# A change to a kernel

A Trainium2 kernel in raw Bass. Each change is traced through the code before it is run; then its result is given, and at the end why.

## The inputs

From the reference program:

~~~python
kernel_name = 'mk_prb_d2_jaxref_r8_c255a3'
~~~

The reference program's inputs, by name, type and shape:

~~~text
L0_attn_hidden_states: float32 [2, 1024, 256]
L0_attn_Wq: float32 [256, 256]
L0_attn_Wk: float32 [256, 256]
L0_attn_Wv: float32 [256, 256]
L0_attn_Wo: float32 [256, 256]
L0_attn_bank_weights: float32 [16, 4]
L0_attn_memories: float32 [4, 16, 16, 16]
L0_attn_memory_norms: float32 [4, 16, 16]
L0_ffn_w_gating: float32 [2, 256, 1024]
L0_ffn_w_linear: float32 [1024, 256]
L1_attn_wq: float32 [256, 3072]
L1_attn_wkv_a: float32 [256, 128]
L1_attn_wkv_b: float32 [64, 4096]
L1_attn_wo: float32 [2048, 256]
L1_attn_kv_norm_w: float32 [64]
L1_ffn_W_router: float32 [256, 8]
L1_ffn_W_gate: float32 [256, 688]
L1_ffn_W_up: float32 [256, 688]
L1_ffn_W_down: float32 [688, 256]
L1_ffn_sA_gate: float32 [256, 8]
L1_ffn_sB_gate: float32 [8, 688]
L1_ffn_sA_up: float32 [256, 8]
L1_ffn_sB_up: float32 [8, 688]
L1_ffn_sA_down: float32 [688, 8]
L1_ffn_sB_down: float32 [8, 256]
L1_ffn_A_gate: float32 [8, 256, 8]
L1_ffn_B_gate: float32 [8, 8, 688]
L1_ffn_A_up: float32 [8, 256, 8]
L1_ffn_B_up: float32 [8, 8, 688]
L1_ffn_A_down: float32 [8, 688, 8]
L1_ffn_B_down: float32 [8, 8, 256]
L1_ffn_expert_bias: float32 [8]
~~~

## The kernel

This version passes the check below. Parts that the changes do not touch are left out, as marked.

~~~python
import concourse.bass as bass
from concourse import mybir
from contextlib import ExitStack
B, T, D = 2, 1024, 256
H0, D0, NB = 16, 16, 4
HID = 1024
H, NOPE, ROPE, VD, KVR = 16, 128, 64, 128, 64
E, RANK, DFF = 8, 8, 688
CH = 512
NC = T // CH
TPC = CH // 128
KD = D // 128
FM = [(m * 128, min(128, DFF - m * 128)) for m in range((DFF + 127) // 128)]
NM = len(FM)
FULL, REST = FM[-1]
UP = FULL + 64
GUP = UP + DFF
# ... lines 18 to 30 left out
def fused_two_layers(nc, x_in, const_in, wq0_in, wo0_in, mem_in, mnorm_in, mrow_in, bw_in, bwself_in,
# ... lines 32 to 36 left out
    with ctx:
        def sb(name, shape, dt=fp32):
            return ctx.enter_context(nc.sbuf_tensor(name, shape, dt))
        def sem(name):
            return ctx.enter_context(nc.semaphore(name))
        xg = sb("xg", [128, NC, TPC, D])
# ... lines 43 to 74 left out
        WDH = sb("WDH", [128, NM, D], bf16)
        WDL = sb("WDL", [128, NM, D], bf16)
        BGH = sb("BGH", [128, DFF], bf16)
        BGL = sb("BGL", [128, DFF], bf16)
        ADH = sb("ADH", [128, NM, 64], bf16)
        ADL = sb("ADL", [128, NM, 64], bf16)
        BRH = sb("BRH", [128, 128], bf16)
        BRL = sb("BRL", [128, 128], bf16)
        BDH = sb("BDH", [128, D], bf16)
# ... lines 84 to 102 left out
        class Cut:
            def __init__(self):
                self.at = 0
            def take(self, words, dt=fp32):
                a = arena[:, self.at:self.at + words]
                self.at += words
                assert self.at <= ARENA, self.at
                return a if dt == fp32 else a.bitcast(dt)
        cut = Cut()
        r_gu = cut.take(KD * 2 * DFF).rearrange("p (k g d) -> p k g d", k=KD, g=2)
        r_wd = cut.take(NM * D).rearrange("p (m d) -> p m d", m=NM)
        r_lora = cut.take(DFF + D)
        r_bgu = cut.take(DFF)
        r_ad = cut.take(NM * 64).rearrange("p (m d) -> p m d", m=NM)
        r_bd = cut.take(D)
        r_kva = cut.take(KD * 128).rearrange("p (k d) -> p k d", k=KD)
        r_wkT = cut.take(H * 64).rearrange("p (h d) -> p h d", h=H)
        assert cut.at <= H * CH
# ... lines 121 to 123 left out
        maxm = arena[:, cut.at:cut.at + CH].bitcast(bf16).rearrange("p (a t c) -> p a t c", a=2, t=TPC)
# ... lines 125 to 132 left out
        cut.at = H * CH
        ex = cut.take(KD * CH).rearrange("p (k n) -> p k n", k=KD)
        sig = cut.take(KD * CH).rearrange("p (k n) -> p k n", k=KD)
        r_wq0 = arena[:, cut.at:cut.at + KD * D].rearrange("p (k d) -> p k d", k=KD)
# ... lines 137 to 140 left out
        r_wg = arena[:, cut.at:cut.at + 2 * KD * HID].rearrange("p (k g d) -> p k g d", k=KD, g=2)
# ... lines 142 to 145 left out
        r_wl = arena[:, cut.at:cut.at + 8 * D].rearrange("p (k d) -> p k d", k=8)
# ... lines 147 to 150 left out
        l0_low = cut.at
# ... lines 152 to 175 left out
        HH = cut.take(NM * CH // 2, bf16).rearrange("p (m n) -> p m n", m=NM)
        HL = cut.take(NM * CH // 2, bf16).rearrange("p (m n) -> p m n", m=NM)
# ... lines 178 to 182 left out
        assert cut.at <= l0_low
        ps = ctx.enter_context(nc.psum_tensor("ps", [128, 8, 512], fp32))
# ... lines 185 to 187 left out
            return ps[:, bank:bank + 2, :].rearrange("p b (t d) -> p (b t) d", t=2)
        loads = ["ident", "const", "small", "wq0", "l0", "wg", "wl", "lora", "gu", "wd", "tail", "kva", "wq", "late"]
        ld = {n: sem("loaded_" + n) for n in loads}
        x_loaded = [sem(f"x_loaded{c}") for c in range(NC)]
        sums_ready = sem("sums_ready")
        wq0_split = sem("wq0_split")
        gates_quantised = sem("gates_quantised")
        prep_mm = sem("prep_mm")
        prep_sum = sem("prep_sum")
# ... lines 197 to 202 stand in the diff
        wqr_hi = sem("wqr_hi")
        g_hi = sem("g_hi")
        g_lo = sem("g_lo")
        prep_dve = sem("prep_dve")
        prep_act = sem("prep_act")
        half_set = sem("half_set")
        pads_set = sem("pads_set")
        link = sem("dve_link")
        names = """var_ready rstd_ready xn_ready xT_ready xnT_ready xhigh_ready xlow_ready xq8_ready xsplit_ready q_ready norm_read e_ready sig_ready
        gu_ready gate_copied up_copied sq_ready inner_ready tanh_ready act8_ready norm_ready r_ready rbc_ready sn_ready comb_done
        combT_ready y0_ready y1_ready fb_ready ra_ready th_ready kvc_ready kvs_ready kss_ready knr_ready ktok_ready
        kT_ready kth_ready ktl_ready xaw_ready xawT_ready zh_ready zl_ready m_ready tt_ready hf_ready hh_ready hs_ready
# ... lines 215 to 219 left out
        S = {n: sem(n) for n in names}
        stored = sem("stored")
# ... lines 222 to 226 left out
        def unit_columns(c, u):
            return slice(min(at for _, _, at in UNITS[c][u]), CH)
# ... lines 229 to 238 left out
        def score_bank(c, u):
            return 2 + u % RING if c else (2, 4, 5)[u]
        def weight_buffer(c, par, u):
            return u % RING if c else 3 * par + u
        def turned_bank(n, pair):
            if isinstance(pair, int) and pair == H // 2 - 1:
                return 1 if n < B * NC - 1 else 3
            return 7 if n % NC else 3
        GU, WD, WQ, G = 0, 4, 4 + NM // 2, 8 + NM // 2
# ... lines 248 to 254 stand in the diff
            return (2, 0, 4)[m % 3]
        def rows_of(m):
            return 128 if m < NM - 1 else 64
        def projection_columns(g):
            return [(slice(0, DFF), slice(0, DFF))] if g == 0 else \
                [(slice(UP + REST, GUP), slice(0, FULL)), (slice(UP, UP + REST), slice(FULL, DFF))]
        def output_bank(n, t):
            return (0, 1, 4, 5)[t] if n == B * NC - 1 else t % 2
        def turned_rows(i, g):
# ... lines 264 to 266 left out
        def token_half(g):
            return slice(g * CH // 2, (g + 1) * CH // 2)
        def query_step(i):
            return i // TPC, i % TPC
        def first_unit(i, units):
            return [i - 7] if 0 <= i - 7 < units else []
        def row(c):
            return slice(c * CH, (c + 1) * CH)
        @block.sync
        def _(sp):
            def load(dst, src, name):
                sp.dma_start(dst, src).then_inc(ld[name], 16)
# ... lines 279 to 290 left out
            load(r_wd[:, 0:NM - 1, :], wd_in[0:(NM - 1) * 128, :].rearrange("(m p) n -> p m n", p=128), "wd")
            load(r_wd[0:FM[-1][1], NM - 1, :], wd_in[(NM - 1) * 128:DFF, :], "wd")
            load(r_kva, wkva_in.rearrange("(k p) n -> p k n", p=128), "tail")
            load(r_bgu, bgu_in, "tail")
            load(r_ad[:, 0:NM - 1, :], ad_in[0:(NM - 1) * 128, :].rearrange("(m p) n -> p m n", p=128), "tail")
            load(r_ad[0:FM[-1][1], NM - 1, :], ad_in[(NM - 1) * 128:DFF, :], "tail")
            load(r_bd[0:64, :], bd_in, "tail")
# ... lines 298 to 307 left out
            for b in range(B):
                for c in range(NC):
                    sp.wait_ge(S["out_added"], (b * NC + c + 1) * TPC)
                    sp.dma_start(out_rows(b, c), xg[:, c]).then_inc(stored, 16)
                    if b + 1 < B:
                        sp.wait_ge(stored, 16 * (b * NC + c + 1))
                        sp.dma_start(xg[:, c], x_rows(b + 1, c)).then_inc(x_loaded[c], 16)
            sp.wait_ge(stored, 16 * B * NC)
        @block.gpsimd
        def _(pool):
            nc.gpsimd.memset(nhalf[:, :], -0.5).then_inc(half_set, 1)
            for part in (GUH[:, :, DFF:UP], GUL[:, :, DFF:UP], BRH[:, :], BRL[:, :], BDL[:, :],
                         WDH[:, NM - 1, :], WDL[:, NM - 1, :], ADH[:, NM - 1, :], ADL[:, NM - 1, :]):
                nc.gpsimd.memset(part, 0.0).then_inc(pads_set, 1)
            pool.wait_ge(half_set, 1)
            def row_scales(n, l):
                for g in range(2):
                    ts = slice(2 * g, 2 * g + 2)
                    pool.wait_ge(S["var_ready"], (n * 2 + l) * 2 + g + 1)
                    nc.gpsimd.tensor_tensor(rstd[:, ts], ve[:, ts], nhalf[:, ts], ALU.pow) \
                        .then_inc(S["rstd_ready"], 1)
            def split_small():
                w = FM[-1][1]
                pairs = [(KVH[:, :, :], KVL[:, :, :], r_kva), (BGH[:, :], BGL[:, :], r_bgu),
                         (ADH[:, 0:NM - 1, :], ADL[:, 0:NM - 1, :], r_ad[:, 0:NM - 1, :]),
                         (ADH[0:w, NM - 1, :], ADL[0:w, NM - 1, :], r_ad[0:w, NM - 1, :]),
                         (BDH[0:64, :], BDL[0:64, :], r_bd[0:64, :])]
# ... lines 335 to 339 left out
                for high, low, full in pairs:
                    nc.gpsimd.tensor_tensor(low, full, high, ALU.subtract).then_inc(prep_small, 1)
            def prep_low(i):
                pool.wait_ge(prep_hi, i + 1)
                if i < WD:
                    k, g = i // 2, i % 2
                    for dst, src_cols in projection_columns(g):
                        last = nc.gpsimd.tensor_tensor(GUL[:, k, dst], r_gu[:, k, g, src_cols], GUH[:, k, dst],
                                                       ALU.subtract)
                    last.then_inc(prep_lo, 1)
                else:
                    for m, w in wd_blocks(i - WD):
                        last = nc.gpsimd.tensor_tensor(WDL[0:w, m, :], r_wd[0:w, m, :], WDH[0:w, m, :], ALU.subtract)
                    last.then_inc(prep_lo, 1)
            pool.wait_ge(ld["wq0"], 16)
            nc.gpsimd.tensor_copy(wq0H[:, :, :], r_wq0).then_inc(wq0_split, 1)
            row_scales(0, 0)
            pool.wait_ge(wq0_split, 1)
            nc.gpsimd.tensor_tensor(wq0L[:, :, :], r_wq0, wq0H[:, :, :], ALU.subtract).then_inc(wq0_split, 1)
            split_small()
            for i in range(WQ):
                prep_low(i)
            for n in range(B * NC):
                row_scales(n, 1)
                pool.wait_ge(S["kss_ready"], n + 1)
                nc.gpsimd.tensor_tensor(knr, kss, nhalf[:, :], ALU.pow).then_inc(S["knr_ready"], 1)
                b, c = n // NC, n % NC
# ... lines 367 to 369 left out
                def diagonal_max(h, par):
                    if c:
                        pool.wait_ge(S["nm_ready"], b * H + h + 1)
                        m = nm[:, :]
                    else:
                        pool.wait_ge(S["max_ready"], jn(h, NJ - 1) + 1)
                        m = pm[:, par, 0:TPC]
                    if not (isinstance(h, int) and h < 2):
                        pool.wait_ge(S["st_ready"], unit_number(b, c, h, 0) - len(UNITS[c]))
                    elif n and isinstance(h, int):
                        pool.wait_ge(S["st_ready"], unit_number(b, c, 0, 0))
                    nc.gpsimd.tensor_tensor(maxd[:, par], identb[:, :].unsqueeze(1).broadcast_to([128, TPC, 128]),
                                            m.unsqueeze(2).broadcast_to([128, TPC, 128]), ALU.mult) \
                        .then_inc(S["maxd_ready"], 1)
                    if not (isinstance(h, int) and h == 0):
                        joined_max(h, par)
# ... lines 386 to 392 left out
                def context(h, par, pairs=None):
                    i = n * H + h
                    if pairs is not None:
# ... lines 396 to 399 left out
                        .then_inc(S["ctok_ready"], 1)
                def step(h, par, pairs=None):
                    if c:
                        context(h - 1, 1 - par, pairs)
                        diagonal_max(h + 1, 1 - par)
                    else:
                        diagonal_max(h + 1, 1 - par)
                        context(h - 1, 1 - par, pairs)
                for i in range(16):
                    u, (q, t) = n * 16 + i, query_step(i)
# ... lines 410 to 416 stand in the diff
                        .then_inc(S["qc_ready"], 1)
                    pool.wait_ge(S["qc_ready"], u + 1)
# ... lines 419 to 429 stand in the diff
                    step(hp * 2 + 1, 1, pairs=hp)
                step(H - 2, 0)
                context(H - 2, 0, H // 2 - 1)
                context(H - 1, 1)
        @block.scalar
        def _(act):
            def load(dst, src, name):
                act.dma_start(dst, src).then_inc(ld[name], 16)
            load(bw[:, :], bw_in, "small")
            load(mrow[:, :], mrow_in, "small")
# ... lines 440 to 446 left out
            def prep_high(i):
                if i < WQ:
                    act.wait_ge(prep_sum, i + 1)
                if i < WD:
                    k, g = i // 2, i % 2
                    for dst, src_cols in projection_columns(g):
                        ins = nc.scalar.copy(GUH[:, k, dst], r_gu[:, k, g, src_cols])
                    ins.then_inc(prep_hi, 1)
                elif i < WQ:
                    for m, w in wd_blocks(i - WD):
                        if m == NM - 1:
# ... lines 458 to 461 left out
                elif i < G:
                    k, hh = (i - WQ) // 2, (i - WQ) % 2
# ... lines 464 to 467 left out
                else:
                    j = i - G
# ... lines 470 to 483 left out
            def layer0(n, last_context=None):
# ... lines 485 to 506 left out
                def prep(*units):
                    if n == 0:
                        for i in units:
# ... lines 510 to 522 left out
                prep(WD, WD + 1)
                tanh(2)
                tanh(3)
                prep(WD + 2, WQ, WQ + 1)
# ... lines 527 to 530 left out
                prep(WQ + 2, WQ + 3)
            def layer1(n):
                b, c = n // NC, n % NC
# ... lines 534 to 538 left out
                nc.scalar.copy(kvs, ps[:, 6, :].rearrange("p (t c) -> p t c", t=TPC)).then_inc(S["kvs_ready"], 1)
                act.wait_ge(S["xawT_ready"], n + 1)
                nc.scalar.copy(ZH, ps[:, 7, :]).then_inc(S["zh_ready"], 1)
                def gate_tanh(m):
                    i, w = n * NM + m, rows_of(m)
                    act.wait_ge(S["m_ready"], i + 1)
                    if m >= 2:
                        act.wait_ge(S["hf_ready"], i - 1)
                    nc.scalar.activation(tt[0:w, m % 2], ps[0:w, gate_bank(m), :], ACT.Tanh, scale=0.5) \
                        .then_inc(S["tt_ready"], 1)
                def hidden_high(m):
                    w = rows_of(m)
                    act.wait_ge(S["hf_ready"], n * NM + m + 1)
                    nc.scalar.copy(HH[0:w, m], hf[0:w, m % 2]).then_inc(S["hh_ready"], 1)
# ... lines 553 to 558 left out
                for m in range(2, NM):
                    gate_tanh(m)
                    hidden_high(m)
                    if n == 0:
                        if m < 4:
                            rope_high(m - 2)
                        prep_high(G + m - 2)
# ... lines 566 to 608 left out
                def step(h, par, pair=None, first=False):
                    for u in range(NU):
                        if c and u == 3 and not first:
                            copy_context(h - 1, 1 - par)
                        if pair is not None and u == (7 if c else 1):
                            context_high(pair)
                        exps(h, par, u)
                    if not c and not first:
                        copy_context(h - 1, 1 - par)
                step(0, 0, first=True)
# ... lines 619 to 629 left out
                if n + 1 < B * NC:
# ... lines 631 to 634 left out
            for n in range(B * NC):
                last_context = layer1(n)
                if n + 1 < B * NC:
# ... lines 638 to 641 left out
        def _(dve):
# ... lines 643 to 653 left out
            def row_stats(n):
                c = n % NC
# ... lines 656 to 665 left out
                for g in range(2):
                    s = slice(2 * g, 2 * g + 2)
                    v.tensor_scalar(ve[:, s], mv[:, s, 1], LN_EPS, None, ALU.add).then_inc(S["var_ready"], 1)
            def normalise_rows(n, l):
                i, c = 2 * n + l, n % NC
                for g in range(2):
                    dve.wait_ge(S["rstd_ready"], 2 * i + g + 1)
                    for t in (2 * g, 2 * g + 1):
                        ins = v.tensor_scalar(xn[:, t, :], xg[:, c, t, :], mv[:, t, 0:1], rstd[:, t:t + 1],
                                              ALU.subtract, ALU.mult)
                    ins.then_inc(S["xn_ready"], 1)
            def prep_add(i):
                dve.wait_ge(prep_mm, i + 1)
                if i < WD:
# ... lines 680 to 682 left out
                    ins = v.scalar_tensor_tensor(r_gu[:, k, g, :], prep_bank(i)[:, 0:DFF], 1.0 / RANK, r_gu[:, k, g, :],
                                                 ALU.mult, ALU.add)
                else:
                    if i == WD:
                        dve.wait_ge(ld["wd"], 32)
                    for a, (m, w) in enumerate(wd_blocks(i - WD)):
# ... lines 689 to 691 left out
            def query_weights_low(j):
                dve.wait_ge(wq_hi, j + 1)
                k, hh = j // 2, j % 2
                v.scalar_tensor_tensor(WQL[:, k, 8 * hh:8 * hh + 8, 0:64],
                                       prep_bank(WQ + j).rearrange("p (h d) -> p h d", h=8), SCALE,
                                       WQH[:, k, 8 * hh:8 * hh + 8, 0:64], ALU.mult, ALU.subtract) \
                    .then_inc(wq_lo, 1)
            def rope_weights_low(k):
                dve.wait_ge(wqr_hi, k + 1)
                v.scalar_tensor_tensor(WQL[:, k, :, 64:128], r_wqr[:, k], SCALE, WQH[:, k, :, 64:128],
                                       ALU.mult, ALU.subtract)
            def output_weights_low(j):
                dve.wait_ge(g_hi, j + 1)
                v.tensor_tensor(GL[:, 2 * j:2 * j + 2, :], prep_bank(G + j).rearrange("p (h d) -> p h d", h=2),
                                GH[:, 2 * j:2 * j + 2, :], ALU.subtract).then_inc(g_lo, 1)
# ... lines 707 to 714 left out
            def add_output(n, t):
                dve.wait_ge(S["o_ready"], n * TPC + t + 1)
                v.tensor_tensor(xg[:, n % NC, t], xg[:, n % NC, t], ps[:, output_bank(n, t), 0:D],
                                ALU.add) \
                    .then_inc(S["out_added"], 1)
            def rows_low(n):
                for g in range(2):
                    dve.wait_ge(S["xhigh_ready"], 2 * n + g + 1)
                    v.tensor_tensor(XL[:, :, token_half(g)], turned_rows(2 * n, g), XH[:, :, token_half(g)],
                                    ALU.subtract).then_inc(S["xlow_ready"], 1)
# ... lines 725 to 728 left out
            def layer0(n, prev, last_context=None):
                def output(t):
                    if prev is not None:
                        add_output(prev, t)
                c = n % NC
                def prep(*units):
                    if prev is None:
                        for i in units:
                            prep_add(i)
                if prev is None:
# ... lines 739 to 752 left out
                if prev is not None:
                    last_context()
                if prev is None:
# ... lines 756 to 799 left out
                v.scalar_tensor_tensor(rlow, rnorm, bankw[:, :], rhigh, ALU.mult, ALU.subtract) \
# ... lines 801 to 807 left out
                if prev is None:
                    dve.wait_ge(ld["wl"], 16)
                    v.tensor_copy(wl8[:, :, :], r_wl, saturate=True)
                output(0)
                gelu_inner(1)
                for j in range(4, 8):
                    weigh(j)
                prep(GU + 3)
                gelu_outer(0, 1)
                output(1)
                prep(WD, WD + 1)
                gelu_inner(2)
# ... lines 820 to 828 stand in the diff
                    dve.wait_ge(S["fb_ready"], 2 * n + g + 1)
                    ts = slice(2 * g, 2 * g + 2)
                    linked(v.tensor_tensor(xg[:, c, ts], token_major_all(6)[:, ts], fb[:, ts], ALU.add))
                for g in range(2):
                    add_feed_forward(g)
                    ts = range(2 * g, 2 * g + 2)
                    for t in ts:
                        ins = v.bn_stats(stats[:, t, :], xg[:, c, t, :])
                    linked(ins)
                    for t in ts:
                        ins = v.bn_aggr(mv[:, t, :], stats[:, t, :])
                    linked(ins)
                    s = slice(2 * g, 2 * g + 2)
                    v.tensor_scalar(ve[:, s], mv[:, s, 1], LN_EPS, None, ALU.add).then_inc(S["var_ready"], 1)
                    if g == 0:
                        output(2)
                normalise_rows(n, 1)
                output(3)
                if prev is None:
                    query_weights_low(2)
                    query_weights_low(3)
                    dve.wait_ge(ld["kva"], 48)
            def last_block_weights():
                dve.wait_ge(pads_set, 9)
                dve.wait_ge(ld["tail"], 80)
# ... lines 854 to 872 stand in the diff
                mine = bi.unsqueeze(3).broadcast_to([128, TPC, E, E])
                other = bi.unsqueeze(2).broadcast_to([128, TPC, E, E])
                v.tensor_tensor(cmp1, other, mine, ALU.is_gt)
                linked(v.tensor_tensor(cmp2, other, mine, ALU.is_equal))
                linked(v.tensor_tensor(cmp2, cmp2, tri.unsqueeze(1).broadcast_to([128, TPC, E, E]), ALU.mult))
                linked(v.tensor_tensor(cmp1, cmp1, cmp2, ALU.add))
                linked(v.tensor_reduce(rank, cmp1, AX.X, ALU.add))
                linked(v.scalar_tensor_tensor(wex, rank, 2.0, th, ALU.is_lt, ALU.mult))
                linked(v.tensor_reduce(den, wex, AX.X, ALU.add))
                linked(v.tensor_scalar(den, den, 1e-8, None, ALU.add))
# ... lines 883 to 891 left out
                dve.wait_ge(S["kvs_ready"], n + 1)
# ... lines 893 to 901 left out
                v.tensor_tensor(ZL, ps[:, 7, :], ZH, ALU.subtract).then_inc(S["zl_ready"], 1)
# ... lines 903 to 909 left out
                def hidden(m):
                    i, p, w = n * NM + m, m % 2, rows_of(m)
                    up = ps[:, gate_bank(m) + 1, :] if m < NM - 1 else ps[64:128, gate_bank(m), :]
                    dve.wait_ge(S["tt_ready"], i + 1)
                    linked(v.scalar_tensor_tensor(a1[0:w, p], tt[0:w, p], 1.0, ps[0:w, gate_bank(m), :],
                                                  ALU.add, ALU.mult))
                    v.scalar_tensor_tensor(hf[0:w, p], a1[0:w, p], 0.5, up,
                                           ALU.mult, ALU.mult).then_inc(S["hf_ready"], 1)
                def hidden_low(m):
                    w = rows_of(m)
                    low = HL[:, m] if m < NM - 1 else HH[64:128, m]
                    dve.wait_ge(S["hh_ready"], n * NM + m + 1)
                    v.tensor_tensor(low, hf[0:w, m % 2], HH[0:w, m], ALU.subtract) \
                        .then_inc(S["hs_ready"], 1)
# ... lines 924 to 927 left out
                linked(v.tensor_tensor(lat[:, :, 65:129], ktok[:, :, 0:64], lat[:, :, 0:64], ALU.subtract))
                dve.wait_ge(S["kth_ready"], n + 1)
                v.tensor_tensor(KTL[:, row(c)], ps[:, 7, :], KTH[:, row(c)], ALU.subtract) \
                    .then_inc(S["ktl_ready"], 1)
                hidden_low(0)
                hidden_low(1)
                for m in range(2, NM):
# ... lines 935 to 945 left out
                v.tensor_tensor(Z2[64:128, :], ps[0:64, 0, :], Z2[0:64, :], ALU.subtract) \
# ... lines 947 to 961 left out
                def q_low(i):
                    u, (q, t) = n * 16 + i, query_step(i)
                    dve.wait_ge(S["qth_ready"], u + 1)
                    v.tensor_tensor(QTL[:, 4 * q:4 * q + 4, t * 128:t * 128 + 128],
                                    ps[:, 2 + i % 2, :].rearrange("p (h c) -> p h c", h=4),
                                    QTH[:, 4 * q:4 * q + 4, t * 128:t * 128 + 128], ALU.subtract) \
# ... lines 968 to 971 left out
                def units(j):
                    return (0, 1) if j == 0 else (j + 1,) if j + 1 < NJ else ()
                def row_max(h, par, j):
                    t, half = rough_tile(c, j)
                    w = (t + 1) * 128 if half == c else 512
                    at = t * (c + 1) + half
                    dve.wait_ge(S["rough_ready"], jn(h, j) + 1)
                    bank = j % 2 + (4 if isinstance(h, int) and h == 0 else 0)
                    v.tensor_reduce(pm[:, par, at:at + 1], ps[:, bank, 0:w], AX.X, ALU.max, negate=True) \
                        .then_inc(S["max_ready"], 1)
# ... lines 982 to 986 left out
                def p_low(h, par, u):
                    p, cols = weight_buffer(c, par, u), unit_columns(c, u)
                    dve.wait_ge(S["ph_ready"], unit_number(b, c, h, u) + 1)
                    v.tensor_tensor(PL[:, p, cols], ps[:, score_bank(c, u), cols], PH[:, p, cols], ALU.subtract) \
                        .then_inc(S["pl_ready"], 1)
                def invert(h):
                    dve.wait_ge(S["cv_ready"], n * H + h + 1)
                    v.reciprocal(linv[:, :], cv[:, :, 64]).then_inc(S["linv_ready"], 1)
                def context_low(pair):
                    dve.wait_ge(S["cth_ready"], n * (H // 2) + pair + 1)
                    at = (lambda q: q[:, pair, :]) if isinstance(pair, int) else \
                        (lambda q: q[:, bass.ds(pair, 1), :].rearrange("p a n -> p (a n)"))
# ... lines 999 to 1007 stand in the diff
                            context_low(pair)
                        if u >= 1:
                            p_low(h, par, u - 1)
                        elif not first:
                            p_low(h - 1, 1 - par, NU - 1)
                        if c and u == 3 and not first:
                            invert(h - 1)
                        if not c and u == 0 and not (isinstance(h, int) and h < 2):
                            invert(h - 2)
                        if pair is not None and c and u == 1:
                            context_low(pair)
                        if last and n + 1 < B * NC and u == ROWS_SLOT[c]:
                            normalise_rows(n + 1, 0)
                def next_stats(i):
                    xr = xg[:, (n + 1) % NC]
                    if i == 0:
                        dve.wait_ge(x_loaded[(n + 1) % NC], ((n + 1) // NC) * 16 + 16)
# ... lines 1025 to 1028 left out
                    elif i == TPC:
# ... lines 1030 to 1032 left out
                    else:
                        for g in range(2):
                            s = slice(2 * g, 2 * g + 2)
                            v.tensor_scalar(ve[:, s], mv[:, s, 1], LN_EPS, None, ALU.add).then_inc(S["var_ready"], 1)
                for i in range(18):
                    if i < 16:
                        rope_sin(i)
                    if i == 17:
                        for j in units(0):
                            row_max(1, 1, j)
                    if i >= 2:
                        q_low(i - 2)
                    if n + 1 < B * NC and 1 <= i <= 6:
                        next_stats(i - 1)
                    for j in first_unit(i, NJ):
                        row_max(0, 0, j)
                    if c and i == 15:
                        join_max(0, 0)
                step(0, 0, first=True)
# ... lines 1052 to 1064 left out
                if n + 1 < B * NC:
# ... lines 1066 to 1069 left out
            for n in range(B * NC):
                last_context = layer1(n)
                if n + 1 < B * NC:
# ... lines 1073 to 1075 left out
            for t in range(TPC):
                add_output(B * NC - 1, t)
        @block.tensor
        def _(pe):
            mm = nc.tensor.matmul
            def prep_product(i):
                if i < WD:
# ... lines 1083 to 1089 left out
                    for n0, n1 in ((0, 512), (512, DFF)):
                        last = mm(prep_bank(i)[:, n0:n1], sa, r_lora[32 * g:32 * g + RANK, D + n0:D + n1],
                                  start=True, stop=True)
                elif i < WQ:
                    pe.wait_ge(prep_sum, WD if i < WD + 2 else i - 1)
                    for a in range(2):
                        m0, w = FM[2 * (i - WD) + a]
                        last = mm(prep_bank(i)[0:w, a * D:a * D + D], r_lora[64:64 + RANK, m0:m0 + w],
                                  r_lora[64:64 + RANK, DFF:DFF + D], start=True, stop=True)
                elif i < G:
                    k, hh = (i - WQ) // 2, (i - WQ) % 2
                    if i < WQ + 2:
                        pe.wait_ge(prep_sum, i - 1)
                        pe.wait_ge(ld["wq"], 32)
                    else:
                        pe.wait_ge(wq_lo, i - WQ - 1)
                    for a in range(8):
                        h = 8 * hh + a
                        last = mm(prep_bank(i)[:, 64 * a:64 * a + 64], r_wqT[:, h, 128 * k:128 * k + 128], r_wkT[:, h, :],
                                  start=True, stop=True)
                else:
# ... lines 1111 to 1118 stand in the diff
                            last = mm(prep_bank(i)[64 * r:64 * r + 64, a * D:a * D + D], r_wvT[:, h, :], r_wo[:, h, :],
                                      start=True, stop=True)
                last.then_inc(prep_mm, 1)
            def split3(ps_out, pairs, start=True, stop=True):
                for i, ((lh, ll), (rh, rl_)) in enumerate(pairs):
                    mm(ps_out, lh, rh, start=start and i == 0, stop=False)
                    mm(ps_out, lh, rl_, start=False, stop=False)
                    last = mm(ps_out, ll, rh, start=False, stop=stop and i == len(pairs) - 1)
                return last
# ... lines 1128 to 1135 left out
            def output_half(n, i):
                t, half = i // 2, i % 2
                tok = slice(t * 128, t * 128 + 128)
                if i < 2:
                    pe.wait_ge(S["ctl_ready"], n * H // 2 + (i + 1) * H // 4)
                if half == 0 and t >= 2 and n < B * NC - 1:
                    pe.wait_ge(S["out_added"], n * TPC + t - 1)
                last = split3(ps[:, output_bank(n, t), 0:D], [((QTH[:, h, tok], QTL[:, h, tok]), (GH[:, h, :], GL[:, h, :]))
# ... lines 1144 to 1151 left out
            def layer0(n, prev, last_context=None):
                def output(*halves):
                    if prev is not None:
                        for i in halves:
                            output_half(prev, i)
                def prep(*units):
                    if prev is None:
                        for i in units:
# ... lines 1160 to 1167 left out
                if prev is None:
# ... lines 1169 to 1172 left out
                for g in range(KD):
                    for k in range(KD):
                        for w in (wq0H, wq0L):
                            mm(ps[:, 4 + g, :], w[:, k, g * 128:g * 128 + 128], XH[:, k, :],
                               start=k == 0 and w is wq0H, stop=False)
# ... lines 1178 to 1183 left out
                if prev is not None:
# ... lines 1185 to 1202 left out
                if prev is None:
# ... lines 1204 to 1208 left out
                if prev is None:
# ... lines 1210 to 1213 left out
                if prev is not None:
# ... lines 1215 to 1217 left out
                if prev is None:
# ... lines 1219 to 1221 left out
                if prev is None:
                    stay_awake(7, 8)
                output(1)
                def spread(j):
                    if j >= 4:
                        pe.wait_ge(S["sn_ready"], n * 8 + j - 3)
                    for r in range(2):
                        dst = ps[:, 2 + j % 4, r * CH // 2:(r + 1) * CH // 2]
                        mm(dst, selb[:, r, j, :], rhigh, start=r == 0, stop=False)
                        last = mm(dst, selb[:, r, j, :], rlow, start=False, stop=r == 1)
# ... lines 1232 to 1252 left out
                prep(WD, WD + 1)
                pe.wait_ge(S["combT_ready"], n + 1)
                for t in range(TPC):
                    mm(token_major(6, t), ident, xg[:, n % NC, t, :], start=t % 2 == 0, stop=False)
# ... lines 1257 to 1261 left out
                prep(WD + 2, WQ)
                output(4, 5)
                pe.wait_ge(S["up_copied"], n * 4 + 4)
                for g in range(2):
                    for q in range(4):
# ... lines 1267 to 1272 left out
                                last = mm(token_major(4, t), act8[:, k, t * 128:t * 128 + 128], wl8[:, k, :],
                                          start=k == 0 and t % 2 == 0, stop=k == 7 and t % 2 == 1)
                        if q == 3:
                            last.then_inc(S["y0_ready"], 1)
                        if q and g == 0:
                            prep(WQ + q)
                output(7)
                stay_awake(2, 10 if prev is None else 8)
            def layer1(n):
                b, c = n // NC, n % NC
# ... lines 1283 to 1291 stand in the diff
                    for k in range(KD):
# ... lines 1293 to 1298 stand in the diff
                    tok = slice(t * 128, t * 128 + 128)
                    last = split3(ps[:, 6, tok], [((XH[:, k, tok], XL[:, k, tok]), (KVH[:, k, :], KVL[:, k, :]))
                                                  for k in range(KD)])
                last.then_inc(S["kvc_ready"], 1)
                def gate_up(m, sides=(0, 1)):
                    m0, w = FM[m]
                    if m >= 3 and 0 in sides:
                        pe.wait_ge(S["hf_ready"], n * NM + m - 2)
                    if m == NM - 1:
                        split3(ps[:, gate_bank(m), :],
# ... lines 1309 to 1311 left out
                    for g in sides:
                        at = m0 + g * (UP + REST)
                        split3(ps[:, gate_bank(m) + g, :],
                               [((GUH[:, k, at:at + 128], GUL[:, k, at:at + 128]), (XH[:, k, :], XL[:, k, :]))
                                for k in range(KD)], stop=False)
                def gate_up_experts(m):
                    m0, w = FM[m]
                    if m == NM - 1:
                        split3(ps[:, gate_bank(m), :], [((BRH[:, :], BRL[:, :]), (ZH, ZL))], start=False) \
                            .then_inc(S["m_ready"], 1)
                        return
                    for g in range(2):
                        r = slice(64 * g, 64 * g + 64)
# ... lines 1325 to 1331 stand in the diff
                pe.wait_ge(S["xaw_ready"], n + 1)
                for t in range(TPC):
                    last = nc.tensor.transpose(ps[:, 7, t * 128:t * 128 + 128], xaw[:, t, :], ident)
                last.then_inc(S["xawT_ready"], 1)
                gate_up(1, sides=(1,))
                gate_up(2, sides=(0,))
                pe.wait_ge(S["zl_ready"], n + 1)
                gate_up_experts(0)
                gate_up_experts(1)
                pe.wait_ge(S["ktok_ready"], n + 1)
                for t in range(TPC):
                    last = nc.tensor.transpose(ps[:, 7, t * 128:t * 128 + 128], ktok[:, t, :], ident)
                last.then_inc(S["kT_ready"], 1)
                gate_up(2, sides=(1,))
                for m in range(2, NM):
                    if m >= 3:
# ... lines 1348 to 1360 stand in the diff
                def down(ms):
                    for m in ms:
                        pe.wait_ge(S["hs_ready"], n * NM + m + 1)
                        for t in range(TPC):
                            tok = slice(t * 128, t * 128 + 128)
                            if m < NM - 1:
                                split3(token_major(6, t), [((HH[:, m, tok], HL[:, m, tok]), (WDH[:, m, :], WDL[:, m, :]))],
                                       start=m == 0 and t % 2 == 0, stop=False)
# ... lines 1369 to 1381 stand in the diff
                if n == 0:
                    pe.wait_ge(g_lo, 4)
                for t in range(TPC):
                    last = nc.tensor.transpose(ps[0:64, 0, t * 128:t * 128 + 128], zw[:, t, :], ident)
                last.then_inc(S["z2T_ready"], 1)
                down(range(4, NM))
                pe.wait_ge(S["z2l_ready"], n + 1)
                for t in range(TPC):
                    tok = slice(t * 128, t * 128 + 128)
                    last = both_halves(token_major(6, t), Z2[:, tok], BDH[:, :], BDL[:, :], stop=t % 2 == 1)
                last.then_inc(S["y2_ready"], 1)
                def project(i):
                    u, (q, t) = n * 16 + i, query_step(i)
                    tok = slice(t * 128, t * 128 + 128)
# ... lines 1396 to 1399 left out
                    split3(ps[:, project_bank(i), :],
                           [((XH[:, k, tok], XL[:, k, tok]),
# ... lines 1402 to 1420 left out
                def units(j):
                    return (0, 1) if j == 0 else (j + 1,) if j + 1 < NJ else ()
                def rough_scores(h, j):
                    t, half = rough_tile(c, j)
                    w = (t + 1) * 128 if half == c else 512
                    first = isinstance(h, int) and h == 0
                    bank = j % 2 + (4 if first else 0)
                    if not (first and j < 2):
                        pe.wait_ge(S["max_ready"], jn(h, j) - 1)
                    elif j == 0:
# ... lines 1431 to 1439 left out
                def scores(h, u):
# ... lines 1441 to 1445 left out
                    elif not c:
                        pe.wait_ge(S["pl_ready"], unit_number(b, c, h, u) - NU + 1)
                    for k, (j, t0, at) in enumerate(UNITS[c][u]):
                        dst, key = ps[:, score_bank(c, u), at:at + (TPC - t0) * 128], slice(j * 128, j * 128 + 128)
                        qh, ql = query(QTH, h, t0, TPC), query(QTL, h, t0, TPC)
                        mm(dst, KTH[:, key], qh, start=k == 0, stop=False)
                        mm(dst, KTH[:, key], ql, start=False, stop=False)
                        mm(dst, KTL[:, key], qh, start=False, stop=False)
                        if j >= TPC * c and not joined(c, j):
                            mm(dst[:, 0:128], maskb[:, :], identb[:, :], start=False, stop=False)
                def less_max(h, par, u):
# ... lines 1457 to 1460 left out
                    for k, (j, t0, at) in enumerate(UNITS[c][u]):
                        end = k == len(UNITS[c][u]) - 1
                        if joined(c, j):
                            last = mm(ps[:, score_bank(c, u), at:at + 128], maxm[:, par, t0, :], identb[:, :],
                                      start=False, stop=end and t0 == TPC - 1)
                            t0, at = t0 + 1, at + 128
                        if t0 < TPC:
                            last = mm(ps[:, score_bank(c, u), at:at + (TPC - t0) * 128], onesb[:, :],
                                      maxd[:, par, t0:TPC, :].rearrange("p t c -> p (t c)"), start=False, stop=end)
                    last.then_inc(S["st_ready"], 1)
                def values(h, par, u, turned=None):
                    if u == 0 and not (isinstance(h, int) and h < 2):
                        pe.wait_ge(S["cv_ready"], n * H + h - 1)
                    if c and u == 0 and turned is not None:
# ... lines 1475 to 1477 left out
                    for k, (j, t0, at) in enumerate(UNITS[c][u]):
                        for t in range(t0, TPC):
                            dst, tok = context_bank(par)[:, t, :], slice(at + (t - t0) * 128, at + (t - t0) * 128 + 128)
                            mm(dst[:, 0:65], PH[:, p, tok], LAT[:, j, 0:65], start=u == 0 and t == 0, stop=False)
                            mm(dst[:, 0:64], PH[:, p, tok], LAT[:, j, 65:129], start=False, stop=False)
                            last = mm(dst[:, 0:65], PL[:, p, tok], LAT[:, j, 0:65], start=False,
# ... lines 1484 to 1493 left out
                def step(h, par, pair=None, turned=None, first=False, last=False):
                    for u in range(NU):
                        if not last and not (first and u == 0):
                            for j in units(u):
                                rough_scores(h + 1, j)
                        if not (first and u in early):
# ... lines 1500 to 1503 left out
                        elif not first:
                            values(h - 1, 1 - par, NU - LAG + u)
                        if pair is not None and u == (6 if c else 0):
                            turn_context(pair)
                early = (2, 3) if c else (1, 2)
                for i in range(18):
# ... lines 1510 to 1513 left out
                    if i == 17:
                        for j in units(0):
# ... lines 1516 to 1520 left out
                step(0, 0, first=True)
# ... lines 1522 to 1532 left out
                for u in range(NU - LAG, NU):
                    if u == NU - 1 and n + 1 < B * NC:
# ... lines 1535 to 1537 left out
                if n + 1 == B * NC:
# ... lines 1539 to 1544 left out
            for n in range(B * NC):
                last_context = layer1(n)
                if n + 1 < B * NC:
                    layer0(n + 1, n, last_context)
            for t in range(TPC):
                output_half(B * NC - 1, 2 * t + 1)
# ... lines 1551 to 1574 left out
def kernel(**inputs):
# ... lines 1576 to 1582 left out
    for g in range(KD):
        for n in range(NB):
            for h in range(8):
                r = slice(h * D0, (h + 1) * D0)
                mem[r, g, n, r] = mems[n, g * 8 + h]
                mnorm[r, g, n, g * 8 + h] = norms[n, g * 8 + h]
    bank = i["L0_attn_bank_weights"]
# ... lines 1590 to 1593 left out
    lora = np.zeros((72, DFF + D), np.float32)
# ... lines 1595 to 1598 left out
    arrays = {
# ... lines 1600 to 1621 left out
        "bgu": np.concatenate([i["L1_ffn_B_gate"].reshape(64, DFF), i["L1_ffn_B_up"].reshape(64, DFF)], 0),
        "ad": i["L1_ffn_A_down"].transpose(1, 0, 2).reshape(DFF, 64),
# ... lines 1624 to 1632 left out
    args.append(nc.dram_tensor("out_dram", (B, T, D), mybir.dt.float32, kind="ExternalOutput").ap())
# ... lines 1634 to 1636 left out
~~~

## The check

Each version is built for the chip and then run in the instruction-level simulator with its race detector on. The run must end, and the outputs must be finite and agree with the reference within bounds. A version can fail by a data race, a semaphore race, a deadlock, NaN or inf, wrong values, a read of memory that it has not written, or a refusal by the build. The simulator fills memory that was never written with NaN and refuses most reads of bytes that still belong to an earlier tile.

## Change 1, to the kernel above

~~~diff
--- before.py
+++ after.py
@@ -197,6 +197,7 @@
         prep_hi = sem("prep_hi")
         prep_lo = sem("prep_lo")
         prep_small = sem("prep_small")
+        last_block_split = sem("last_block_split")
         prep_link = sem("prep_link")
         wq_hi = sem("wq_hi")
         wq_lo = sem("wq_lo")
@@ -248,7 +249,7 @@
         def prep_bank(i):
             if i < WD:
                 return ps[:, 0:2, :].rearrange("p b n -> p (b n)")
-            return ps[:, (7 if i < G + 3 else gate_bank(3)) if i >= G else (i - WD) % 2, :]
+            return ps[:, (6, 7, 6, gate_bank(3))[i - G] if i >= G else (i - WD) % 2, :]
         def wd_blocks(j):
             return [(2 * j + a, FM[2 * j + a][1]) for a in range(2)]
         def gate_bank(m):
@@ -410,7 +411,7 @@
                     cs = cos[:, TPC * c + t, :].unsqueeze(1).broadcast_to([128, 4, 64])
                     if i >= 2:
                         pool.wait_ge(S["qr_ready"], u - 1)
-                    if i == (15 if c else 12):
+                    if not c and i == 12:
                         diagonal_max(0, 0)
                     pool.wait_ge(S["qn_ready"], u + 1)
                     nc.gpsimd.tensor_tensor(qr1[:, i % 2], qtok[:, i % 4, :, 64:128], cs, ALU.mult) \
@@ -419,11 +420,13 @@
                     pool.wait_ge(S["qrope_parts"], u + 1)
                     nc.gpsimd.tensor_tensor(qtok[:, i % 4, :, 64:128], qr1[:, i % 2], qr2[:, i % 2], ALU.add) \
                         .then_inc(S["qr_ready"], 1)
-                if n + 1 < B * NC:
-                    row_scales(n + 1, 0)
+                if c:
+                    diagonal_max(0, 0)
                 pool.wait_ge(S["qt_ready"], n * 16 + 16)
                 joined_max(0, 0)
                 diagonal_max(1, 1)
+                if n + 1 < B * NC:
+                    row_scales(n + 1, 0)
                 step(1, 1)
                 with pool.Fori(1, H // 2 - 1) as hp:
                     step(hp * 2, 0)
@@ -820,9 +823,10 @@
                 gelu_inner(3)
                 prep(WD + 2)
                 gelu_outer(2)
+                if prev is None:
+                    query_weights_low(0)
                 gelu_outer(3)
                 if prev is None:
-                    query_weights_low(0)
                     query_weights_low(1)
                 dve.wait_ge(S["y1_ready"], n + 1)
                 def add_feed_forward(g):
@@ -854,19 +858,19 @@
                 for g in range(2):
                     r, at = slice(64 * g, 64 * g + 64), slice(64 * g, 64 * g + REST)
                     linked(v.tensor_copy(BRH[r, at], r_bgu[r, FULL:DFF]))
-                    v.tensor_tensor(BRL[r, at], r_bgu[r, FULL:DFF], BRH[r, at], ALU.subtract).then_inc(prep_small, 1)
-                v.tensor_copy(ADH[64:64 + REST, NM - 1, :], r_ad[0:REST, NM - 1, :]).then_inc(prep_small, 1)
-                v.tensor_copy(BDH[64:128, :], r_bd[0:64, :]).then_inc(prep_small, 1)
+                    v.tensor_tensor(BRL[r, at], r_bgu[r, FULL:DFF], BRH[r, at], ALU.subtract).then_inc(last_block_split, 1)
+                v.tensor_copy(ADH[64:64 + REST, NM - 1, :], r_ad[0:REST, NM - 1, :]).then_inc(last_block_split, 1)
+                v.tensor_copy(BDH[64:128, :], r_bd[0:64, :]).then_inc(last_block_split, 1)
             def layer1(n):
                 b, c = n // NC, n % NC
-                if n == 0:
-                    last_block_weights()
                 for g in range(2):
                     dve.wait_ge(S["xnT_ready"], 2 * n + 1 + g)
                     ts = token_half(g)
                     linked(v.tensor_copy(XH[:, :, ts], xnT[:, :, ts]))
                     v.tensor_tensor(XL[:, :, ts], xnT[:, :, ts], XH[:, :, ts], ALU.subtract) \
                         .then_inc(S["xsplit_ready"], 1)
+                if n == 0:
+                    last_block_weights()
                 dve.wait_ge(S["th_ready"], n + 1)
                 linked(v.tensor_scalar(th, th, 1.0, 0.5, ALU.add, ALU.mult))
                 linked(v.tensor_tensor(bi, th, ebias[:, :].unsqueeze(1).broadcast_to([128, TPC, E]), ALU.add))
@@ -999,9 +1003,12 @@
                     v.tensor_tensor(at(QTL), ps[:, turned_bank(n, pair), :], at(QTH), ALU.subtract).then_inc(S["ctl_ready"], 1)
                 def step(h, par, pair=None, first=False, last=False):
                     for u in range(NU):
-                        if not last and not (first and u == 0):
-                            for j in units(u):
-                                row_max(h + 1, 1 - par, j)
+                        if first and not c:
+                            tiles = units(1) + units(2) if u == 1 else ()
+                        else:
+                            tiles = () if last or first and u == 0 else units(u)
+                        for j in tiles:
+                            row_max(h + 1, 1 - par, j)
                         if c and not last and u == NU - 2:
                             join_max(h + 1, 1 - par)
                         if pair is not None and not c and u == 2:
@@ -1111,8 +1118,13 @@
                     j = i - G
                     if j == 0:
                         pe.wait_ge(ld["late"], 48)
+                        pe.wait_ge(S["kvs_ready"], 1)
+                    elif j == 1:
+                        pe.wait_ge(S["ktl_ready"], 1)
+                    elif j == 2:
+                        pe.wait_ge(g_lo, 1)
                     else:
-                        pe.wait_ge(g_lo, j)
+                        pe.wait_ge(S["hf_ready"], 4)
                     for a in range(2):
                         for r in range(2):
                             h = 2 * (2 * j + a) + r
@@ -1283,9 +1295,6 @@
                 transposes(2 * n + 1)
                 if n == 0:
                     pe.wait_ge(ld["kva"], 48)
-                    pe.wait_ge(wq_lo, 4)
-                    pe.wait_ge(prep_lo, WQ)
-                    pe.wait_ge(prep_small, 9)
                 for t in range(TPC):
                     if t % 2 == 0:
                         pe.wait_ge(S["xnT_ready"], 2 * n + 1 + t // 2)
@@ -1293,6 +1302,8 @@
                         last = mm(token_major(4, t)[:, 0:136], xnT[:, k, t * 128:t * 128 + 128], ra[:, k, :],
                                   start=k == 0, stop=k == KD - 1)
                 last.then_inc(S["ra_ready"], 1)
+                if n == 0:
+                    pe.wait_ge(prep_small, 5)
                 for t in range(TPC):
                     if t % 2 == 0:
                         pe.wait_ge(S["xsplit_ready"], 2 * n + 1 + t // 2)
@@ -1325,7 +1336,12 @@
                         last = split3(ps[0:w, gate_bank(m) + g, :],
                                       [((BGH[r, m0:m0 + w], BGL[r, m0:m0 + w]), (ZH[r, :], ZL[r, :]))], start=False)
                     last.then_inc(S["m_ready"], 1)
+                if n == 0:
+                    pe.wait_ge(prep_lo, WQ)
                 gate_up(0)
+                if n == 0:
+                    pe.wait_ge(wq_lo, 4)
+                    pe.wait_ge(last_block_split, 4)
                 if n:
                     pe.wait_ge(S["out_added"], n * TPC)
                 gate_up(1, sides=(0,))
@@ -1348,13 +1364,10 @@
                         gate_up(m)
                     gate_up_experts(m)
                     if n == 0:
-                        if m == 2:
-                            pe.wait_ge(S["ktl_ready"], 1)
-                        if m == NM - 1:
-                            pe.wait_ge(S["hf_ready"], 4)
-                            pe.wait_ge(g_lo, 3)
                         prep_product(G + m - 2)
                 pe.wait_ge(S["ktl_ready"], n + 1)
+                if n == 0:
+                    pe.wait_ge(g_lo, 3)
                 def both_halves(dst, high_over_low, high_twice, low_over_zero, stop):
                     mm(dst, high_over_low, high_twice, start=False, stop=False)
                     return mm(dst, high_over_low, low_over_zero, start=False, stop=stop)
@@ -1369,13 +1382,16 @@
                             else:
                                 both_halves(token_major(6, t), HH[:, m, tok], WDH[:, m, :], WDL[:, m, :], stop=False)
                 down((0, 1, 2))
-                pe.wait_ge(S["hs_ready"], n * NM + NM)
-                for t in range(TPC):
-                    tok = slice(t * 128, t * 128 + 128)
-                    split3(ps[:, 1, t * 64:t * 64 + 64], [((HH[:, m, tok], HL[:, m, tok]), (ADH[:, m, :], ADL[:, m, :]))
-                                                          for m in range(NM - 1)], stop=False)
-                    last = both_halves(ps[:, 1, t * 64:t * 64 + 64], HH[:, NM - 1, tok],
-                                       ADH[:, NM - 1, :], ADL[:, NM - 1, :], stop=True)
+                pe.wait_ge(S["hf_ready"], n * NM + NM - 1)
+                for m in range(NM):
+                    pe.wait_ge(S["hs_ready"], n * NM + m + 1)
+                    for t in range(TPC):
+                        tok, dst = slice(t * 128, t * 128 + 128), ps[:, 1, t * 64:t * 64 + 64]
+                        if m < NM - 1:
+                            split3(dst, [((HH[:, m, tok], HL[:, m, tok]), (ADH[:, m, :], ADL[:, m, :]))],
+                                   start=m == 0 and t == 0, stop=False)
+                        else:
+                            last = both_halves(dst, HH[:, m, tok], ADH[:, m, :], ADL[:, m, :], stop=t == TPC - 1)
                 last.then_inc(S["z_ready"], 1)
                 down((3,))
                 pe.wait_ge(S["zw_ready"], n + 1)
~~~

### Trace

1. Hunks in diff order.
 - New semaphore `last_block_split`.
 - `prep_bank`: units G..G+3 go to banks 6, 7, 6 and `gate_bank(3)` (was 7, 7, 7, `gate_bank(3)`).
 - Pool: for c=1 `diagonal_max(0, 0)` moves from i=15 to after the loop; `row_scales(n + 1, 0)` moves behind `diagonal_max(1, 1)`.
 - DVE: `query_weights_low(0)` moves ahead of `gelu_outer(3)`.
 - DVE: four increments move from `prep_small` to `last_block_split`; `last_block_weights()` moves behind the XH/XL split.
 - DVE `step`: for the first head at c=0, tile 3 joins tile 2 at u=1.
 - PE: new waits in `prep_product` for j=0..3.
 - PE `layer1`: waits on wq_lo, prep_lo and prep_small move later; the m=2 and m=5 waits go; `g_lo` 3 is added before `down`.
 - PE: the z product in bank 1 becomes m-outer, with one start.

2. Constants. DFF=688 gives NM=6, FULL=640, REST=48. WD=4, WQ=7, G=11. `gate_bank` is (2,0,4)[m%3], so m=0..5 use 2,0,4,2,0,4, with the up half in the next bank for m<5. `prep_bank(G+3)` is bank 2. `gate_bank` is defined below `prep_bank` but resolved at the call.

3. Unit G+0, bank 6, issued at m=2. What else lives there? The kvc product, copied by `nc.scalar.copy(kvs, ps[:, 6, :]...)`, which increments `kvs_ready`. The new line `pe.wait_ge(S["kvs_ready"], 1)` orders it, and PE has also passed `ktok_ready` 1 by then. Closed.

4. Unit G+1, bank 7, m=3. The former content is kT, read by ACT into KTH and then by DVE in the KTL subtract with `ktl_ready`. DVE waits `kth_ready` first, so `ktl_ready` 1 covers both readers. Closed.

5. Unit G+2, bank 6, m=4. G+0's readers are ACT (GH) and DVE `output_weights_low(0)`, which waits `g_hi` 1 and increments `g_lo`. `pe.wait_ge(g_lo, 1)` covers both.
 Unit G+3, bank 2, m=5: `hf_ready` 4 means `hidden(3)` has read banks 2 and 3, after `tt_ready` 4, so ACT is done too. m=5 itself uses bank 4. Closed.

6. Can `down` overwrite banks 6-7 too soon? `down((0, 1, 2))` writes `token_major(6, t)`. The new `g_lo` 3 ahead of it covers G+0, G+1 and G+2. Bank 2 is next taken by the query transposes, behind the kept `pe.wait_ge(g_lo, 4)`.
 Deadlock? Formerly G+j waited `g_lo` j at the same trip (G+3 `g_lo` 3 and `hf_ready` 4). The waits now are the same or weaker on those semaphores, `kvs_ready` precedes `ktok_ready`, and `ktl_ready` moves from m=2 to m=3. No new cycle.

7. The `prep_small` count. `pairs` has 5 entries and its loop increments once each; the DVE function increments two in its g loop plus two, making 4. The old 9 splits into 5 and 4. PE waits 5 before kvc, which reads KVH/KVL; BGH, BGL, ADH and ADL are covered by the same 5. `last_block_split` 4 precedes `gate_up(1, sides=(0,))`, and the first consumers of BRH, ADH's upper rows and BDH come at m=5 or after. Each semaphore now has one incrementing engine. Closed.

8. Are pads and raw weights ready at `gate_up(0)`? It reads GUH/GUL columns 0:128 and, for g=1, 752:880; the pad is DFF:UP = 688:704, so it reads no pad. `prep_lo` WQ = 7 sits directly before it. DVE waits `pads_set` 9 before `last_block_split`, so m=5's pads are ordered through that. The ra matmuls in banks 4-5 use xnT and ra, not the prepared weights.

9. Banks 0/1 and `wq_lo`. `prep_bank(WQ+j)` is (3+j)%2 = 1,0,1,0. `gate_up(0)` uses banks 2,3; `gate_up(1)` uses 0,1 and comes after `wq_lo` 4. Closed.

10. DVE order with `last_block_weights` later. It waits Pool memsets and loads "tail" only; XH/XL are now earlier, so PE's `xsplit_ready` is met sooner. PE stops at `last_block_split` 4 while DVE needs nothing from behind that point to reach it. No cycle. Raw r_bgu, r_ad and r_bd sit in the first H*CH words; the four increments come after their DVE reads, so PE and everything behind it is ordered.

11. `query_weights_low(0)` before `gelu_outer(3)`: does `wq_hi` 1 depend on `gelu_outer(3)`? DVE has just done `prep(WD + 2)`, which needs PE unit 6. PE's call is `prep(WD + 2, WQ)`, so unit 7 follows at once, needing `prep_sum` 6 (already met) and `ld["wq"]` 32. ACT's `prep(WD + 2, WQ, WQ + 1)` follows `tanh(3)`, whose input `gelu_inner(3)` is earlier on DVE. Its block on WQ+1 comes after WQ's increment. The SP lines that issue the "wq" load are left out; on the printed lines there is no cycle.

12. Pool moves. For c=1, Pool now issues qr(15) before waiting `nm_ready`, which only releases PE earlier. Formerly the nm read preceded qr(15); could DVE's `join_max(1, 1)` now overwrite nm first? That join is at u=NU-2 of step 0. By then DVE has done `p_low(0, 0, ...)`, needing `ph_ready`, hence `st_ready` from `less_max`, whose operand is maxd. The wait in `less_max` is in omitted lines, but operand maxd cannot be read without it.
 `row_scales(n + 1, 0)`: DVE needs `rstd_ready` only at `ROWS_SLOT` of the last step, long after `diagonal_max(1, 1)`; ve is not rewritten before that. Closed.

13. DVE `step` at c=0. NU is 3 from `(2, 4, 5)[u]`, and `pm[:, par, 0:TPC]` gives NJ=4; `units(1)+units(2)` = (2,)+(3,). Together with `units(0)` at i=17, all four tiles run once, in order.
 Does DVE wait at u=1 for rough tile 3 while PE waits for `p_low(0, 0, 0)`? PE emits rough(1,2) at u=1 and rough(1,3) at u=2, the latter needing the maximum of tile 1, done at i=17. Units 1 and 2 are in `early`, so no scores stand between. Only values(0,0,0) at u=1 would close a cycle, which happens if the value lag is 1. LAG is in omitted lines; with lag 2 or 3, values(0,0,0) comes after rough(1,3) and there is no cycle. This is the open point.

14. z in bank 1. Who last read it? m=4's up half is bank 1, read by `hidden(4)`; `hf_ready` n*6+5 covers it. Starts: only m=0, t=0 has start. The Trainium skill's PSUM page says a first matmul clears the bits of the whole bank on the quadrants written, and a later non-first matmul overwrites where bits are clear. With 128 output rows, t=1..3 at m=0 overwrite at disjoint 64-column ranges, then m=1..5 accumulate. Per-m `hs_ready` waits cover HH/HL[m]; for m=5 the wait is for the sixth increment. No later start in bank 1 precedes `z_ready`. Values match the former sums.

15. Forecast. Every changed bank has a named wait between its readers and the new writer, the counts agree (5+4=9), and accumulation starts are sound. The riskiest new access is G+2 into bank 6, closed by `pe.wait_ge(g_lo, 1)`, with `g_lo` 3 before `down`. The remaining risk is a deadlock at step 13, or via the "wq" load at step 11, neither shown by printed lines. The version is expected to pass.

Verdict before the run: it passes the check (chance of passing: 80 in 100).

### Result

The version passed the check. It also gave the right result on a Trainium2 chip.

## Why change 1 passed

A near version failed with a data race:

~~~text
PsumBankConflict: PSUM bank conflict (core 0): PE WRITE(ps) and the earlier DVE READ(ps) both use PSUM bank 1, partitions 0-31, and nothing orders them: the earlier instruction is DVE instruction #491 and engine PE is only synchronized with DVE instructions through #486.
[cut]
~~~

From that version to this one:

~~~diff
--- before.py
+++ after.py
@@ -1383,4 +1383,5 @@
                                 both_halves(token_major(6, t), HH[:, m, tok], WDH[:, m, :], WDL[:, m, :], stop=False)
                 down((0, 1, 2))
+                pe.wait_ge(S["hf_ready"], n * NM + NM - 1)
                 for m in range(NM):
                     pe.wait_ge(S["hs_ready"], n * NM + m + 1)
~~~

The easiest break is the reordered z product. It writes `ps[:, 1, t * 64:t * 64 + 64]`. With `gate_bank` `(2, 0, 4)[m % 3]`, m=4's up half is also bank 1, and `hidden(4)` reads it on DVE.

The old block waited `hs_ready` for n*NM + NM, so all six hidden blocks were finished. The m-outer loop starts after `hs_ready` n*NM + 1. Before it, `down((0, 1, 2))` has reached only n*NM + 3 and `gate_up(5)` only `hf_ready` n*NM + 3, which is `hidden(2)`; at n = 0 `prep_product(G + 3)` also waits `hf_ready` 4, which is `hidden(3)`, and the `g_lo` 3 ahead of `down` comes from `output_weights_low(2)`, behind `hidden(4)` on DVE, so the gap is at n = 1 and later. The line `pe.wait_ge(S["hf_ready"], n * NM + NM - 1)` waits for the fifth, `hidden(4)`.

The near version differs by that line alone. Its message reports a PE write and an earlier DVE read in bank 1 with PE synchronized only through #486, not #491; #491 is likely `hidden(4)`'s read of `up`, since the message does not name the source line.

The deciding rule is in the message and the Trainium skill's PSUM page: different engines' accesses to one bank and quadrant must be ordered. The single start is sound by that page's bit rule: t=1 to 3 use disjoint columns whose bits the start cleared.

The trace in hindsight. The forecast was right. Step 14 decided it: it names bank 1, m=4's up half and `hf_ready` n*6+5, the very line the near version lacks. Step 15 instead ranks G+2 into bank 6 as riskiest; the runs shown report no conflict on that pair.

Recounted: 5+4=9 increments, columns 752:880, and banks 1,0,1,0 for units WQ to WQ+3.

Step 13 rested on `LAG`, whose value is left out; step 11 on the gating of the "wq" load; step 6 on what next takes bank 2; step 12 on the waits in `less_max`. The pass settles that neither deadlock doubt, steps 11 and 13, occurs in this version, and the simulator found no race at the other two.

To carry over. When an accumulation loop is turned so that its first write no longer follows the wait for the last block, find which earlier reader of that PSUM bank the old wait covered, and check that a wait before the first write still reaches it.
